# A change to a kernel

A Trainium2 kernel in raw Bass. Each change is traced through the code before it is run; then its result is given, and at the end why.

## The inputs

The reference program's inputs, by name, type and shape:

~~~text
x: float32 [8, 100, 512]
ctx_2048: float32 [8, 361, 512]
L0_attn_proj_in_w: float32 [512, 512]
L0_attn_proj_in_b: float32 [512]
L0_attn_proj_out_w: float32 [512, 512]
L0_attn_proj_out_b: float32 [512]
L0_attn_A: float32 [512, 16]
L0_attn_B_w: float32 [16, 512]
L0_attn_C_w: float32 [512, 16]
L0_attn_D_param: float32 [512]
L0_xattn_ln_w: float32 [512]
L0_xattn_ln_b: float32 [512]
L0_xattn_wq: float32 [2048, 512]
L0_xattn_wq_scale: float32 []
L0_xattn_q_in_scale: float32 [512]
L0_xattn_wqx: float32 [2048, 512]
L0_xattn_wqx_scale: float32 []
L0_xattn_qx_in_scale: float32 [512]
L0_xattn_wk: float32 [1024, 512]
L0_xattn_wk_scale: float32 []
L0_xattn_k_in_scale: float32 [512]
L0_xattn_wv: float32 [1024, 512]
L0_xattn_wv_scale: float32 []
L0_xattn_v_in_scale: float32 [512]
L0_xattn_w_kv_x: float32 [2048, 512]
L0_xattn_qln_w: float32 [128]
L0_xattn_qln_b: float32 [128]
L0_xattn_kln_w: float32 [128]
L0_xattn_kln_b: float32 [128]
L0_xattn_qxln_w: float32 [128]
L0_xattn_qxln_b: float32 [128]
L0_xattn_kxln_w: float32 [128]
L0_xattn_kxln_b: float32 [128]
L0_xattn_wproj: float32 [512, 4096]
L0_xattn_proj_w_scale: float32 []
L0_xattn_proj_in_scale: float32 []
L0_xattn_proj_smooth: float32 [4096]
L0_ffn_w1: float32 [2048, 512]
L0_ffn_b1: float32 [2048]
L0_ffn_w2: float32 [512, 2048]
L0_ffn_b2: float32 [512]
L1_attn_wq: float32 [512, 3072]
L1_attn_wkv_a: float32 [512, 192]
L1_attn_wkv_b: float32 [128, 4096]
L1_attn_wo: float32 [2048, 512]
L1_xattn_q_w: float32 [512, 512]
L1_xattn_q_b: float32 [512]
L1_xattn_k_w: float32 [512, 512]
L1_xattn_k_b: float32 [512]
L1_xattn_v_w: float32 [512, 512]
L1_xattn_v_b: float32 [512]
L1_xattn_k_img_w: float32 [512, 512]
L1_xattn_k_img_b: float32 [512]
L1_xattn_v_img_w: float32 [512, 512]
L1_xattn_v_img_b: float32 [512]
L1_xattn_o_w: float32 [512, 512]
L1_xattn_o_b: float32 [512]
L1_xattn_norm_q_w: float32 [512]
L1_xattn_norm_k_w: float32 [512]
L1_xattn_norm_k_img_w: float32 [512]
L1_ffn_w_gate_up: float32 [4096, 512]
L1_ffn_w_proj: float32 [512, 2048]
~~~

## The kernel

This version passes the check below. Parts that the changes do not touch are left out, as marked.

~~~python
import numpy as np
import concourse.bass as bass
from concourse import mybir
from contextlib import ExitStack
F32 = mybir.dt.float32
BF16 = mybir.dt.bfloat16
F32R = mybir.dt.float32r
I16 = mybir.dt.int16
ACT = mybir.ActivationFunctionType
ALU = mybir.AluOpType
AX_X = mybir.AxisListType.X
P = 128
B, T, D = 8, 100, 512
N = B * T
C = D // P
HALF = N // 2
TC = 361
S = 16
# ... lines 19 to 27 left out
PARAM_AT, _at = {}, 0
for _name, _w in PARAM_WIDTHS.items():
    PARAM_AT[_name] = _at
# ... lines 31 to 42 left out
def layer_norm(nc, core, tag, src, dst, eps, affine=None, fetch=None):
    QUARTER = N // 4
    with ExitStack() as ctx:
        cen = ctx.enter_context(nc.sbuf_tensor(f"{tag}_cen", [P, C, N], F32))
        sq = ctx.enter_context(nc.sbuf_tensor(f"{tag}_sq", [P, C, N], F32))
        std = ctx.enter_context(nc.sbuf_tensor(f"{tag}_std", [P, N], F32))
        spare = ctx.enter_context(nc.sbuf_tensor(f"{tag}_spare", [P, 1], F32))
        mean_ready, cen_ready, sq_ready, var_ready, std_ready, inv_ready, scaled = (core.sem(f"{tag}_{n}") for n in (
# ... lines 51 to 73 left out
        def _(act):
# ... lines 75 to 81 left out
            if affine:
                for i, tok in enumerate(quarters):
                    act.wait_ge(scaled, i + 1)
                    for c in range(C):
                        act.activation(dst[:, c, tok], cen[:, c, tok], ACT.Identity,
                                       scale=core.param(affine[0], c), bias=core.param(affine[1], c))
# ... lines 88 to 98 left out
class HalfNorm:
    def __init__(self, core, tag, src, dst, eps, mean_bank, var_banks, sem=None, row_sums=()):
        self.row_sums = row_sums
        self.core, self.src, self.dst, self.eps = core, src, dst, eps
# ... lines 103 to 170 left out
    def scale(self, dve, u, i):
# ... lines 172 to 179 left out
def mixer_stage(nc, core, a, fetch):
    X = core.X
    with ExitStack() as ctx:
        def sb(name, shape, dt=F32):
            return ctx.enter_context(nc.sbuf_tensor(f"mix_{name}", shape, dt))
# ... lines 185 to 218 left out
        def tokens(halves):
# ... lines 220 to 223 left out
        def _(sp):
# ... lines 225 to 231 left out
            sp.dma_start(core.ident[:, :], a["ident"]).then_inc(sem["ident_in"], 16)
            fetch(sp)
            sp.wait_ge(sem["zeros"], 1)
            for h in range(2):
                sp.wait_ge(sem["acc_ready"], adds_through(max(n for n, (halves, l) in enumerate(lag_groups) if h in halves)))
                for j in range(LAGS):
                    rows = slice(j * S, (j + 1) * S)
# ... lines 239 to 298 left out
            act.dma_start(core.params[:, :], a["params"]).then_inc(sem["params_in"], 16)
# ... lines 300 to 374 left out
        def _(pool):
            pool.memset(moved[:, :], 0.0).then_inc(sem["zeros"], 1)
            for n, (halves, l) in enumerate(lag_groups):
# ... lines 378 to 384 left out
                pool.tensor_tensor(out, out, lagged(prod[:, n % 4, :], halves, m),
                                   ALU.add).then_inc(sem["acc_ready"], 1)
            for n, (h, c) in enumerate(groups[:-1]):
                pool.wait_ge(sem["out_res"], n + 1)
                pool.tensor_tensor(X[:, c, cols(h)], X[:, c, cols(h)], res[:, c, :],
                                   ALU.add).then_inc(sem["out_ready"], 1)
# ... lines 391 to 396 left out
GW = sum(KIND_COLS)
ROUND = 1.5 * 2.0 ** 20
PARTS = 5
# ... lines 400 to 403 left out
CTX_SLOTS = 2
EXPONENT_BITS = 0x7F80
FP8_MIN_NORMAL = 2.0 ** -6
# ... lines 407 to 413 stand in the diff
    units = [(h, n) for h in range(2) for n in range(4)]
    scale_inputs_after = {0: 1, 6: 2, 8: 3, 11: 4, 13: 5, 15: 6, 18: 7}
    scale_weights_after = {1: 1, 2: 2, 4: 3, 5: 4, 7: 5}
    with ExitStack() as ctx:
        def sb(name, shape, dt=F32):
            return ctx.enter_context(nc.sbuf_tensor(f"nq_{name}", shape, dt))
# ... lines 420 to 422 left out
        third = sb("context", [P, C, TC])
# ... lines 424 to 427 left out
        gain, shift, spare = sb("gain", [P, 4, C]), sb("shift", [P, 4, C]), sb("spare", [P, 1])
        stage = sb("stage", [P, STAGES, D])
        last_stage = core.norm_std[0:B, 0:D]
        S_ = {n: core.sem(f"nq_{n}") for n in (
            "x_added", "mean_ready", "cen_ready", "sq_ready", "sq_added", "var_ready", "all_ready", "one_ready", "inv_ready", "lno_ready",
            "one_inv", "ratio", "in_recip", "gains", "scaled", "clip_done", "exponent", "magic", "summed", "quantised",
            "w_sum", "w_mean", "w_scaled", "w_hi", "w_lo", "v_rest", "v_mid", "v_low", "edge", "v_mm", "v_out")}
        v_saved = [core.sem(f"nq_v_saved{r}") for r in range(STAGES)]
        block = ctx.enter_context(nc.Block())
        def half_of(h):
            return slice(h * HALF, (h + 1) * HALF)
        def quarter_of(q):
            return slice(q * QUARTER, (q + 1) * QUARTER)
        def spread(t):
            return t.unsqueeze(1).broadcast_to([P, C, QUARTER])
        def rows_of(u):
            return TILES[V_UNITS[u][1]][1] if u < len(V_UNITS) else B
        @block.sync
        def _(sp):
# ... lines 447 to 453 stand in the diff
                        sp.dma_start(slots[b % 3], a["context"][b + 3]).then_inc(ring_in[b % 3], 16)
                    else:
# ... lines 456 to 462 stand in the diff
        def _(pe):
            def average(bank, h, added, done):
                pe.wait_ge(added, 2 * h + 2)
                pe.matmul(psum[:, bank, 0:HALF], core.avg[:, :], work[:, 0, half_of(h)], start=True, stop=True).then_inc(done, 1)
            def value_unit(u):
                b, i = V_UNITS[u]
                t0, rows = TILES[i]
                if i == 0:
                    pe.wait_ge(ring_in[b % 3], 16 * (b // 3 + 1))
# ... lines 472 to 479 left out
            pe.wait_ge(early_in["values"], 32)
# ... lines 481 to 493 left out
        def _(act):
            def scale_weights(j):
                if j == 0:
                    act.wait_ge(S_["w_mean"], 1)
                if j == PARTS:
                    for k in range(C):
                        last = act.activation(w_raw[:, k, V_COL:V_COL + P], w_raw[:, k, V_COL:V_COL + P], ACT.Copy,
                                              scale=core.param("v_in", k))
# ... lines 502 to 512 left out
            def scale_inputs(j):
# ... lines 514 to 519 left out
                for c in range(C):
                    last = act.activation(work[:, c, half_of(j % 2)], cen[:, c, half_of(h)], ACT.Identity,
                                          scale=gain[:, n, c:c + 1], bias=shift[:, n, c:c + 1])
# ... lines 523 to 594 left out
                dve.tensor_tensor(t, y[:, r], m[:, r], ALU.add).then_inc(S_["summed"], 1)
# ... lines 596 to 646 left out
def grouped_attention(nc, core, a, xqf, xqv, w_raw, weights, kv_raw, o_raw, yf, abs_sums, tern, last_rows_saved,
                      first_contexts, std_rows):
    X, psum, ctxT, nrm, two, v3 = core.X, core.psum, core.ctx, tern.nrm, weights.two, weights.v3
    R2 = TILES[2][1]
    with ExitStack() as ctx:
        def sb(name, shape, dt=F32):
            return ctx.enter_context(nc.sbuf_tensor(f"qa_{name}", shape, dt))
# ... lines 654 to 660 left out
        rows = core.norm_std[0:PARTS, 0:HALF]
# ... lines 662 to 668 left out
        out_scale, spare = sb("out_scale", [P, 1]), sb("spare", [P, 1])
        mx, nm, sums, rsum = sb("mx", [T, 4]), sb("nm", [T, 4]), sb("sums", [T, 4]), sb("rsum", [T, 4])
        prob = sb("prob", [T, 2, TC + T])
        pT = sb("pT", [P, 8, T])
# ... lines 673 to 678 left out
        S_ = {n: core.sem(f"qa_{n}") for n in (
            "measured",
            "w_in", "kv_in", "o_in", "sm_in", "scales",
            "w_sum", "w_mean", "w_scaled", "w_hi", "w_lo", "v_scaled", "v_hi", "v_rest", "v_mid", "v_low",
            "o_hi", "o_lo", "rsm_ready", "row_scale_in",
            "unit_mm", "raw_ready", "sq_ready", "hi_ready", "lo_ready", "var_mm", "rows_std", "inv_ready", "inv_saved", "inv_in",
# ... lines 685 to 765 left out
        def _(pe):
            ident = core.ident
# ... lines 768 to 906 left out
        def _(act):
# ... lines 908 to 941 left out
            def exps(n):
                act.wait_ge(S_["nm_ready"], n + 1)
                for h in range(2):
                    act.activation(prob[:, h, 0:TC], psum[0:T, 6 + h, 0:TC], ACT.Exp, scale=QK_SCALE,
                                   bias=nm[:, h:h + 1], accum_out=sums[:, h:h + 1])
                    last = act.activation(prob[:, h, TC:TC + T], psum[0:T, 6 + h, TC:TC + T], ACT.Exp,
                                          scale=QK_SCALE, bias=nm[:, 2 + h:3 + h], accum_out=sums[:, 2 + h:3 + h])
# ... lines 949 to 1095 left out
                dve.tensor_scalar(nm[:, :], mx[:, :], -QK_SCALE, None, ALU.mult).then_inc(S_["nm_ready"], 1)
# ... lines 1097 to 1270 left out
def ternary_ffn_stage(nc, core, a, tern, early):
    X, psum = core.X, core.psum
    LEAD, nrm, half = 2, tern.nrm, core.half
    with ExitStack() as ctx:
        def sb(name, shape, dt=F32):
            return ctx.enter_context(nc.sbuf_tensor(f"tf_{name}", shape, dt))
# ... lines 1277 to 1281 left out
        spare = sb("spare", [P, 1])
        parts = sb("parts", [P, 2, C, N], F32R)
        S_ = {n: core.sem(f"tf_{n}") for n in (
            "part_hi", "part_lo", "last_mean", "up_low", "down_low", "up_ready", "down_ready", "h_mm", "hid_ready", "hi_ready", "h2_ready", "y_all", "y_out")}
# ... lines 1286 to 1468 left out
def gated_ffn_stage(nc, core, a, w, nrm, scratch):
    X, psum = core.X, core.psum
    with ExitStack() as ctx:
        def sb(name, shape, dt=F32):
            return ctx.enter_context(nc.sbuf_tensor(f"gf_{name}", shape, dt))
# ... lines 1474 to 1477 left out
        sq, ssq, rms = sb("sq", [P, 2, HALF]), sb("ssq", [P, 2, HALF]), sb("rms", [P, 2, HALF])
        scaled = sb("scaled", [P, C, HALF])
        spare = sb("spare", [P, 1])
        S_ = {n: core.sem(f"gf_{n}") for n in (
            "zeroed", "part_hi", "part_lo", "h_mm", "gate_ready", "hid_ready", "hi_ready", "h2_ready", "y_all", "y_out",
            "sq_ready", "ssq_ready", "ssq_mm", "rms_ready", "inv_ready", "scaled_ready", "last_mean", "saved")}
# ... lines 1484 to 1703 left out
NOPE, ROPE, LORA, HEADS = 128, 64, 128, 16
QUADS = HEADS // 4
LA_SCALE = float(1.0 / np.sqrt(NOPE + ROPE))
class LatentEarly:
    def __init__(self, nc, ctx):
        self.both = ctx.enter_context(nc.sbuf_tensor("la_w_both", [P, 2 * C * 2 * P], F32))
# ... lines 1710 to 1712 left out
        self.w_qt = ctx.enter_context(nc.sbuf_tensor("la_w_qt", [P, 4, D], F32))
# ... lines 1714 to 1720 left out
class TernaryEarly:
    LEAD, SLOTS = 3, 8
    def __init__(self, nc, core, w_raw):
        self.core = core
        self.first = w_raw[:, :, :].rearrange("p c o -> p (c o)").rearrange("p (s x) -> p s x", s=self.LEAD)
        self.nrm = HalfNorm(core, "tf_ln", core.X, core.X, 1e-5, (5, 7, 6, None), ((7, 7), (6, 6), (7, 7), (5, 6)),
                            nc.alloc_semaphore, [("mean", 2), ("var", 2)])
        (self.totalled, self.all_sum, self.scale_ready, self.half_ready) = self.sems = tuple(
            nc.alloc_semaphore(f"tf_{n}") for n in ("totalled", "all_sum", "scale_ready", "half_ready"))
# ... lines 1730 to 1738 left out
class LastGated:
    def __init__(self, nc, core, ctx):
# ... lines 1741 to 1743 left out
        self.stored = nc.alloc_semaphore("gf_stored_beside")
        self.image_keys_in, self.context_in = (nc.alloc_semaphore(f"itp_{n}") for n in ("image_keys_in", "first_context_in"))
def latent_attention_stage(nc, core, a, Y, nrm, early, last, scratch, stored):
# ... lines 1747 to 1754 left out
    X, psum = core.X, core.psum
# ... lines 1756 to 1768 left out
    with ExitStack() as ctx:
        def sb(name, shape, dt=F32):
            return ctx.enter_context(nc.sbuf_tensor(f"la_{name}", shape, dt))
        w_a, w_rot, w_qt, w_kt = early.w_a, early.w_rot, early.w_qt, early.w_kt
        w_q, w_vt = sb("w_q", [P, C, 4 * LORA]), sb("w_vt", [P, 4, LORA])
# ... lines 1774 to 1778 left out
        qT, q_rot, oT = core.room[:, 1], sb("q_rot", [P, 2, N]), sb("oT", [P, 4, N])
        by_cos, by_sin = sb("by_cos", [P, 2, HALF]), sb("by_sin", [P, 2, HALF])
        mx, nm, sums, rsum = (sb(x, [T, 2, 4]) for x in ("mx", "nm", "sums", "rsum"))
        prob, pT = sb("prob", [T, 2, 4, T]), sb("pT", [T, 2, 4, T])
        spare = sb("spare", [P, 4])
        raw = sb("gf_raw", [P, 2, 3, D])
        mag, sign, scale = (sb(f"gf_{x}", [P, 2, 3, D], BF16) for x in ("mag", "sign", "scale"))
# ... lines 1786 to 1790 left out
        S_ = {n: core.sem(f"la_{n}") for n in (
            "tables_in", "values_in", "join_mm", "join_out", "lat_t", "lat_s_out", "lat_mm", "lat_out", "krot_parts", "krot_ready", "masks",
            "unit_mm", "act", "dve", "turned", "qrot_ready", "s_mm", "max_done", "nm_ready", "exp_done", "rsum_ready",
            "prob_ready", "pt_mm", "pt_out", "o_mm", "o_out", "proj_mm", "proj_out", "copied",
            "gw_ready", "mag_ready", "sign_ready", "sum_mm", "scale_ready", "big_ready", "big_scale", "what_ready",
            "diff_ready", "made_ready")}
        S_.update(wa_in=early.wa_in, wrot_in=early.wrot_in, keys_in=early.keys_in)
# ... lines 1798 to 1840 left out
        def _(pe):
            ident = core.ident
# ... lines 1843 to 2026 left out
        def _(dve):
# ... lines 2028 to 2032 left out
                dve.tensor_scalar(nm[:, r, :], mx[:, r, :], -LA_SCALE, None, ALU.mult).then_inc(S_["nm_ready"], 1)
# ... lines 2034 to 2069 left out
                dve.tensor_tensor(by_batch(by_cos[:, i, :]), by_batch(raw), four(cos), ALU.mult).then_inc(S_["turned"], 1)
# ... lines 2071 to 2088 left out
            for h in range(2):
                for j in range(2):
                    rows = slice(j * ROPE, (j + 1) * ROPE)
# ... lines 2092 to 2143 left out
        def _(pool):
# ... lines 2145 to 2158 left out
            def quad(g):
                for x in range(4 if g + 1 < QUADS else 3):
# ... lines 2161 to 2164 left out
                    pool.dma_start(scratch[g, x], made[x % 2][:, :, :].rearrange("p u o -> p (u o)").bitcast(F32)).then_inc(stored, 16)
                    if x == 1 or (x == 3 and g + 1 < QUADS):
                        pool.wait_ge(stored, g * 64 + 16 * (x + 1))
            for g in range(QUADS):
                quad(g)
IMG = 257
# ... lines 2171 to 2177 stand in the diff
        v = outer.enter_context(nc.sbuf_tensor("it_v", [P, B, 3, D], F32))
# ... lines 2179 to 2185 stand in the diff
        h = 2 * p + j
        rows = slice((h % 4) * HD, (h % 4 + 1) * HD)
        mm = pe.matmul(psum[0:T, 2 * (p % 2) + j, 0:TC], qn[rows, h // 4, b * T:(b + 1) * T],
                       kT[rows, h // 4, b, :], start=True, stop=True)
    return mm
def image_text_projections(nc, core, a, Y, qn, kT, v, rms, values, early, last, scratch, stored):
    X, psum = core.X, core.psum
    EPS = 1e-5
    RING = 3
    groups = [("k", 0, 0, TC), ("k", 1, 0, TC), ("q", 0, 0, HALF), ("k", 2, 0, TC), ("k", 3, 0, TC), ("q", 1, 0, HALF)] + [
        ("k", b, 0, TC) for b in range(4, B)]
    with ExitStack() as ctx:
        def sb(name, shape, dt=F32):
            return ctx.enter_context(nc.sbuf_tensor(f"itp_{name}", shape, dt))
        w = [sb("w_q", [P, C, D]), early.w_qt, sb("w_kt", [P, C, D])]
        ctxT = sb("context", [P, RING, C, TC])
        sq = early.both[:, 0:C * HALF].rearrange("p (c t) -> p c t", c=C)
# ... lines 2203 to 2209 stand in the diff
        block = ctx.enter_context(nc.Block())
        def half_of(h):
            return slice(h * HALF, (h + 1) * HALF)
        def quarter_of(q):
            return slice(q * QUARTER, (q + 1) * QUARTER)
        def spread(t):
            return t.unsqueeze(1).broadcast_to([P, C, QUARTER])
# ... lines 2217 to 2227 left out
        def _(sp):
# ... lines 2229 to 2234 left out
            sp.dma_start(w[0][:, :, :], a["it_q"]).then_inc(S_["w_q"], 16)
            load_context(2)
            for b in range(B):
# ... lines 2238 to 2244 stand in the diff
        @block.tensor
        def _(pe):
            def mean(h):
                pe.wait_ge(S_["ln_summed"], 2 * h + 2)
                pe.matmul(psum[:, 6 + h, 0:HALF], core.avg[:, :], qn[:, 0, half_of(h)], start=True, stop=True).then_inc(
                    S_["mean_ready"], 1)
            def variance(h):
                pe.wait_ge(S_["sq_added"], 2 * h + 2)
                pe.matmul(psum[:, 6 + h, 0:HALF], core.avg[:, :], qn[:, 0, half_of(h)], start=True, stop=True).then_inc(
                    S_["var_ready"], 1)
            def products(g, c, q, segment):
                x0, x1, wi, _, _ = segment
# ... lines 2257 to 2272 left out
            image, text = segments(groups[0])
# ... lines 2274 to 2304 left out
        def _(act):
            def root(n):
# ... lines 2307 to 2309 left out
                act.activation(rms[:, n % 2, 0:width(groups[n])], psum[:, 4 + n % 2, 0:width(groups[n])], ACT.Sqrt,
                               scale=1.0 / D, bias=core.eps[1e-6]).then_inc(S_["rms_ready"], 1)
# ... lines 2312 to 2341 left out
        def _(pool):
            def between_sums(n):
                pool.wait_ge(S_["sq_summed"], 2 * n + 2)
            for y in range(3):
                between_sums(1 + y // 2)
                pool.tensor_tensor(last.diff[:, y, :], last.what[:, y, :], last.gw[:, y, :], ALU.subtract).then_inc(
                    S_["last_diff"], 1)
            for y in range(3):
                between_sums(2 + (1 + y) // 2)
# ... lines 2351 to 2359 stand in the diff
            def add_rows(h, src, done):
                dve.tensor_tensor(qn[:, 0:2, half_of(h)], src[:, 0:2, half_of(h)], src[:, 2:4, half_of(h)], ALU.add).then_inc(
# ... lines 2362 to 2369 stand in the diff
                dve.tensor_tensor(Y[:, :, quarter_of(q)], Y[:, :, quarter_of(q)], spread(mean), ALU.subtract).then_inc(
                    S_["cen_ready"], 1)
            for h in range(2):
                dve.wait_ge(S_["ln_sq_ready"], 2 * h + 2)
                add_rows(h, qn, S_["sq_added"])
            for h in range(2):
                dve.wait_ge(S_["std_ready"], h + 1)
                dve.reciprocal(std[:, half_of(h)], std[:, half_of(h)]).then_inc(S_["ln_inv_ready"], 1)
                dve.wait_ge(S_["ln_inv_ready"], h + 1)
                for q in (2 * h, 2 * h + 1):
                    dve.tensor_tensor(X[:, :, quarter_of(q)], Y[:, :, quarter_of(q)], spread(std[:, quarter_of(q)]),
                                      ALU.mult).then_inc(S_["ln_normed"], 1)
            for n, g in enumerate(groups):
                dve.wait_ge(S_["sq_ready"], n + 1)
                if n + 1 == len(groups):
                    parts = [sq[:, c, 0:width(g)] for c in range(C)]
                    dve.wait_ge(S_["sq_summed"], 2 * n)
                    dve.tensor_tensor(parts[0], parts[0], parts[1], ALU.add).then_inc(S_["sq_summed"], 1)
                    dve.wait_ge(S_["sq_summed"], 2 * n + 1)
                    dve.tensor_tensor(parts[0], parts[0], parts[2], ALU.add).then_inc(S_["sq_summed"], 1)
                    dve.wait_ge(S_["sq_summed"], 2 * n + 2)
                    dve.wait_ge(S_["sq_ready"], n + 2)
                    dve.tensor_tensor(parts[0], parts[0], parts[3], ALU.add).then_inc(S_["sq_summed"], 1)
                    continue
                for i, terms in enumerate((2, 1)):
# ... lines 2395 to 2397 left out
                    dve.tensor_tensor(into, into, other, ALU.add).then_inc(S_["sq_summed"], 1)
                dve.wait_ge(S_["rms_ready"], n + 1)
                r = rms[:, n % 2, 0:width(g)]
                dve.reciprocal(r, r).then_inc(S_["inv_ready"], 1)
                dve.wait_ge(S_["inv_ready"], n + 1)
                for c in range(C):
                    for x0, x1, _, _, nw in segments(g):
# ... lines 2405 to 2485 stand in the diff
            def keep_busy(count):
                for i in range(count):
                    pe.matmul(psum[:, 6 + i % 2, 0:HALF], core.ones[:, :], qn[:, i % C, 0:HALF], start=True, stop=True)
            keep_busy(8)
            for n, (b, p) in enumerate(order):
                pe.wait_ge(S_["exp_done"], n + 1)
                if n + 2 <= LAST:
                    scores(*order[n + 2])
                turn_probs(n, p)
                if n:
                    weigh(*order[n - 1])
            def project(i):
                c, h = i % C, i // C
                if 2 <= i < C:
                    pe.wait_ge(S_["proj_out"], i - 1)
                for k in range(C):
                    mm = pe.matmul(project_bank(i), w_o[:, k, c * P:(c + 1) * P], oT[:, k, h * HALF:(h + 1) * HALF],
                                   start=(k == 0), stop=(k == C - 1))
                mm.then_inc(S_["proj_mm"], 1)
            weigh(B - 1, PAIRS - 1)
# ... lines 2506 to 2516 stand in the diff
            project(C)
            pe.wait_ge(S_["proj_out"], C)
            nrm.mean(pe, 0)
# ... lines 2520 to 2523 left out
        @block.scalar
        def _(act):
            def result_out(b):
# ... lines 2527 to 2535 stand in the diff
                if n >= 2:
                    act.wait_ge(S_["pt_mm"], n - 1)
# ... lines 2538 to 2544 stand in the diff
                    result_out(b - 1)
            result_out(B - 1)
            act.activation(spare[:, :], core.eps[1.0], ACT.Sqrt)
            for i in range(2):
                nrm.square(act, 0, i)
            for i in range(2):
                nrm.root(act, 0, i)
# ... lines 2552 to 2578 stand in the diff
                dve.tensor_copy(pT[0:R2, n % 2, 4:6, :],
                                psum[0:R2, 5, 0:2 * T].rearrange("p (i t) -> p i t", t=T)).then_inc(S_["pt_out"], 1)
            def normalise_last(i):
                if i < 2 * C:
                    c = i // 2
                    x0, x1, nw = ((0, IMG, "nki_w"), (IMG, TC, "nk_w"))[i % 2]
                    keys = kT[:, c, B - 1, x0:x1]
                    dve.wait_ge(S_["last_inv"], 1)
                    last = dve.scalar_tensor_tensor(keys, keys, core.param(nw, c), last_rms[:, x0:x1], ALU.mult, ALU.mult)
                    if i == 2 * C - 1:
                        last.then_inc(S_["last_keys"], 1)
            v_b, v_img_b = (core.params[:, PARAM_AT[x]:PARAM_AT[x] + C] for x in ("v_b", "v_img_b"))
            dve.tensor_tensor(vb[:, :], v_b, v_img_b, ALU.add).then_inc(S_["vb_ready"], 1)
            maxima(0)
# ... lines 2593 to 2607 stand in the diff
                xs = X[:, c, h * HALF:(h + 1) * HALF]
                dve.scalar_tensor_tensor(xs, project_bank(i), core.param("o_b", c), xs, ALU.add,
                                         ALU.add).then_inc(S_["proj_out"], 1)
            for i in range(C):
                add_out(i)
            dve.wait_ge(S_["proj_out"], C)
# ... lines 2614 to 2619 left out
            nrm.scale(dve, 0, 0)
            add_out(C + 2)
            nrm.scale(dve, 0, 1)
# ... lines 2623 to 2641 stand in the diff
        core.psum = ctx.enter_context(nc.psum_tensor("psum", [P, 8, 512], F32))
        core.bank = [core.psum[:, i, :] for i in range(8)]
        def sb(name, shape, dt=F32):
            return ctx.enter_context(nc.sbuf_tensor(name, shape, dt))
        core.X = sb("X", [P, C, N])
        core.room, core.norm_std = sb("room", [P, 2, C, N]), sb("norm_std", [P, N])
        core.room_at = lambda at, width: core.room[:, :, :, :].rearrange("p i c t -> p (i c t)")[:, at:at + width]
        core.keep = sb("keep", [P, 4 * HALF], F32R)
        core.params = sb("params", [P, NPARAM])
        core.ident, core.avg = sb("ident", [P, P]), sb("avg", [P, P])
        core.ones = sb("ones", [P, P])
        core.same64 = sb("same64", [P, P], BF16)
        consts = sb("consts", [P, 6])
        core.eps = {1e-5: consts[:, 0:1], 1e-6: consts[:, 1:2], 1.0: consts[:, 2:3],
                    float(np.finfo(np.float32).eps): consts[:, 3:4], -1.0: consts[:, 4:5], 1e-5 * 1e-5: consts[:, 5:6]}
# ... lines 2657 to 2663 stand in the diff
        middle = ctx.enter_context(ExitStack())
        early = LatentEarly(nc, middle)
        lead = middle.enter_context(ExitStack())
        w_raw = lead.enter_context(nc.sbuf_tensor("qa_w_raw", [P, C, GW], F32))
        tern = TernaryEarly(nc, core, w_raw)
        with ExitStack() as front:
            core.ctx = front.enter_context(nc.sbuf_tensor("context", [P, CTX_SLOTS, C, TC], F32))
            kv_raw = early.both[:, 0:2 * C * 256].rearrange("p (s c o) -> p s c o", s=2, c=C)
            o_raw = early.w_qt
            yf = early.w_kt[:, :, :].rearrange("p h l -> p (h l)")[:, 0:4 * T].rearrange("p (j t) -> p j t", t=T)
            w_vi = early.both[:, 0:2 * C * 256].rearrange("p (c o) -> p c o", c=C)
            early_in = {n: nc.alloc_semaphore(f"early_{n}_in") for n in ("values", "weights")}
            early_in["last_rows_saved"] = nc.alloc_semaphore("nq_last_rows_saved")
            early_in["first_contexts"] = [nc.alloc_semaphore(f"qa_first_context{r}") for r in range(CTX_SLOTS)]
            ring_in = [nc.alloc_semaphore(f"nq_context_in{r}") for r in range(CTX_SLOTS + 1)]
            def fetch_early(sp):
                sp.dma_start(w_vi, a["it_vi"]).then_inc(early_in["values"], 16)
                sp.dma_start(o_raw[:, :, :], a["it_vt"]).then_inc(early_in["values"], 16)
                sp.dma_start(w_raw[:, :, :], a["qa_w"][0]).then_inc(early_in["weights"], 16)
                for b in range(CTX_SLOTS):
                    sp.dma_start(core.ctx[:, b], a["context"][b]).then_inc(ring_in[b], 16)
            mixer_stage(nc, core, a, fetch_early)
            core.release()
            xqf = front.enter_context(nc.sbuf_tensor("qa_xqf", [P, 3, C, N], F32R))
            xqv = core.room_at(2 * PARTS * HALF, C * N // 2).bitcast(BF16).rearrange("p (c t) -> p c t", c=C)
# ... lines 2689 to 2695 stand in the diff
            core.release()
            core.held.append(last_rows_saved)
            core.held += first_contexts
            grouped_attention(nc, core, a, xqf, xqv, w_raw, weights, kv_raw, o_raw, yf, abs_sums, tern, last_rows_saved,
# ... lines 2700 to 2704 left out
        with ExitStack() as rest:
            stored = nc.alloc_semaphore("gf_stored")
            Y = core.room[:, 0]
            last = LastGated(nc, core, rest)
            latent_attention_stage(nc, core, a, Y, tern.nrm, early, last, scratch, stored)
            core.release()
# ... lines 2711 to 2717 stand in the diff
            gated_ffn_stage(nc, core, a, w, nrm, scratch)
            core.release()
# ... lines 2720 to 2722 left out
def columns(v):
    v = np.asarray(v)
    return np.broadcast_to(v.reshape(1, 1), (P, 1)) if v.size == 1 else v.reshape(-1, P).T
# ... lines 2726 to 2753 left out
def lay_out(i):
    i = {k: np.asarray(v) for k, v in i.items()}
    l0, l1 = "L0_xattn_", "L1_xattn_"
    src = dict(proj_in_b="L0_attn_proj_in_b", proj_out_b="L0_attn_proj_out_b", D_param="L0_attn_D_param",
# ... lines 2758 to 2765 left out
               nq_w=l1 + "norm_q_w", nk_w=l1 + "norm_k_w", nki_w=l1 + "norm_k_img_w")
    packed = []
    for name in PARAM_WIDTHS:
        cols = columns(i[src[name]])
# ... lines 2770 to 2776 left out
    return dict(
        x=k_major(x.T), params=np.ascontiguousarray(np.concatenate(packed, axis=1)),
        ident=np.eye(P, dtype=np.float32),
# ... lines 2780 to 2810 left out
~~~

## The check

Each version is built for the chip and then run in the instruction-level simulator with its race detector on. The run must end, and the outputs must be finite and agree with the reference within bounds. A version can fail by a data race, a semaphore race, a deadlock, NaN or inf, wrong values, a read of memory that it has not written, or a refusal by the build. The simulator fills memory that was never written with NaN and refuses most reads of bytes that still belong to an earlier tile. The race detector takes semaphore waits and drains, with what follows from them, as order. Queue order serves between TensorE's matmuls and transposes, except in the row-tile case below; on another engine it does not order a compute instruction's write after an earlier compute instruction's read, whatever the distance. It also counts as data races, when nothing orders them, two engines on one PSUM bank and 32-partition quadrant, reads included; two matmuls from different row tiles of one tiling mode into one bank and quadrant; and two Pool instructions in which different Q7 cores both read or both write the same 16 partitions, the cores being counted from each operand's start partition. A wait on an engine's compute instruction covers its earlier compute instructions. Most reads of SBUF or PSUM bytes last written under another tensor's name are refused, padding included.

## Change 1, to the kernel above

~~~diff
--- before.py
+++ after.py
@@ -407,7 +407,7 @@
 TILES = [(0, P), (P, P), (2 * P, TC - 2 * P)]
 QK_SCALE = float(1.0 / np.sqrt(P))
 V_UNITS = [(b, i) for b in range(B) for i in range(3)]
-def norm_quantise_stage(nc, core, a, tokens, w_raw, weights, w_vi, w_vt, early_in, ring_in, values, last_rows):
+def norm_quantise_stage(nc, core, a, tokens, w_raw, weights, w_vi, w_vt, early_in, ring_in, values):
     X, psum = core.X, core.psum
     EPS = 1e-5
     RING, STAGES = 4, 4
@@ -447,7 +447,8 @@
             sp.dma_start(third[:, :, :], a["context"][2]).then_inc(ring_in[2], 16)
             for u, (b, i) in enumerate(V_UNITS):
                 sp.wait_ge(S_["v_out"], u + 1)
-                sp.dma_start(values[b, i, 0:rows_of(u)], stage[0:rows_of(u), u % STAGES, :]).then_inc(v_saved[u % STAGES], 16)
+                first = int(i == 2)
+                sp.dma_start(values[b, i, first:rows_of(u)], stage[first:rows_of(u), u % STAGES, :]).then_inc(v_saved[u % STAGES], 16)
                 if i == 2 and b + 3 != B:
                     sp.wait_ge(S_["edge"], b + 1)
                     if b + 3 < B:
@@ -456,7 +457,7 @@
                         sp.dma_start(slots[b % 3], a["context"][b % 3]).then_inc(early_in["first_contexts"][b % 3], 16)
             u = len(V_UNITS)
             sp.wait_ge(S_["v_out"], u + 1)
-            sp.dma_start(last_rows, last_stage).then_inc(early_in["last_rows_saved"], 16)
+            sp.dma_start(values[:, 2, 0, :], last_stage).then_inc(early_in["last_rows_saved"], 16)
             for r in range(STAGES):
                 sp.wait_ge(v_saved[r], 16 * len(range(r, u, STAGES)))
         @block.tensor
@@ -2171,7 +2172,7 @@
 TXT = TC - IMG
 HD = 32
 IT_SCALE = float(1.0 / np.sqrt(np.float32(HD)))
-def image_text_stage(nc, core, a, Y, values, last_rows, early, nrm, last, scratch, stored):
+def image_text_stage(nc, core, a, Y, values, early, nrm, last, scratch, stored):
     with ExitStack() as outer:
         qn = core.room[:, 1]
         kT = outer.enter_context(nc.sbuf_tensor("it_kT", [P, C, B, TC], F32))
@@ -2179,7 +2180,7 @@
         rms = outer.enter_context(nc.sbuf_tensor("itp_rms", [P, 2, HALF], F32))
         image_text_projections(nc, core, a, Y, qn, kT, v, rms, values, early, last, scratch, stored)
         core.release()
-        image_text_attention(nc, core, a, qn, kT, v, rms[:, 1, 0:TC], last_rows, Y, early, nrm)
+        image_text_attention(nc, core, a, qn, kT, v, rms[:, 1, 0:TC], Y, early, nrm)
         core.release()
 def pair_scores(pe, psum, qn, kT, b, p):
     for j in range(2):
@@ -2203,7 +2204,7 @@
         std = core.norm_std
         spare = sb("spare", [P, 1])
         S_ = {n: core.sem(f"itp_{n}") for n in (
-            "ln_summed", "mean_ready", "cen_ready", "ln_sq_ready", "sq_added", "var_ready", "std_ready", "ln_inv_ready", "ln_normed",
+            "ln_summed", "mean_ready", "cen_ready", "ln_sq_ready", "sq_added", "var_ready", "std_ready", "ln_inv_ready", "ln_normed", "q_scaled",
             "w_q", "w_kt", "v_in", "kq_mm", "kq_out", "sq_ready", "sq_summed",
             "ssq_mm", "rms_ready", "inv_ready", "normed", "last_diff", "last_made")}
         c_in = [core.sem(f"itp_ctx{r}") for r in range(RING)]
@@ -2238,7 +2239,7 @@
                 if b + 3 < B:
                     load_context(b + 3)
                 sp.dma_start(v[:, b, 0:2, :], values[b, 0:2].rearrange("i p o -> p i o")).then_inc(S_["v_in"], 16)
-                sp.dma_start(v[1:TILES[2][1], b, 2, :], values[b, 2, 1:TILES[2][1]]).then_inc(S_["v_in"], 16)
+                sp.dma_start(v[0:TILES[2][1], b, 2, :], values[b, 2, 0:TILES[2][1]]).then_inc(S_["v_in"], 16)
             sp.wait_ge(S_["v_in"], 32 * B)
             sp.wait_ge(stored, 16 * (FC - 2))
             sp.wait_ge(last.stored, 16)
@@ -2351,9 +2352,6 @@
                 pool.wait_ge(S_["last_diff"], y + 1)
                 pool.tensor_tensor(last.made[:, y, :], last.gw[:, y, :], last.diff[:, y, :], ALU.add).then_inc(
                     S_["last_made"], 1)
-            for b in range(0, B, 2):
-                between_sums(4 + b // 4)
-                pool.memset(v[0:1, b:b + 2, 2, :], 0.0)
             pool.wait_ge(S_["last_made"], 3)
         @block.vector
         def _(dve):
@@ -2362,8 +2360,11 @@
                     done, 1)
                 dve.wait_ge(done, 2 * h + 1)
                 dve.tensor_tensor(qn[:, 0, half_of(h)], qn[:, 0, half_of(h)], qn[:, 1, half_of(h)], ALU.add).then_inc(done, 1)
+            nq_w = core.params[:, PARAM_AT["nq_w"]:PARAM_AT["nq_w"] + C]
             for h in range(2):
                 add_rows(h, Y, S_["ln_summed"])
+            dve.tensor_scalar(nq_w, nq_w, IT_SCALE, None, ALU.mult).then_inc(S_["q_scaled"], 1)
+            dve.wait_ge(S_["q_scaled"], 1)
             for q in range(4):
                 dve.wait_ge(S_["mean_ready"], q // 2 + 1)
                 mean = psum[:, 6 + q // 2, (q % 2) * QUARTER:(q % 2 + 1) * QUARTER]
@@ -2405,81 +2406,73 @@
                         last = dve.scalar_tensor_tensor(place(g)[:, c, x0:x1], place(g)[:, c, x0:x1], core.param(nw, c),
                                                         r[:, x0:x1], ALU.mult, ALU.mult)
                 last.then_inc(S_["normed"], 1)
-def image_text_attention(nc, core, a, qn, kT, v, last_rms, last_rows, oT, early, nrm):
+def image_text_attention(nc, core, a, qn, kT, v, last_rms, oT, early, nrm):
     X, psum = core.X, core.psum
     PAIRS = HEADS // 2
     R2 = TILES[2][1]
     LAST = B * PAIRS - 1
-    AT_ROOT = 400
-    turns = {3: 0, 4: 1, 5: 2, 6: 3}
+    AT_ROOT = 4
     with ExitStack() as ctx:
         def sb(name, shape, dt=F32):
             return ctx.enter_context(nc.sbuf_tensor(f"it_{name}", shape, dt))
-        v_last, spare = sb("v_last", [1, B, D]), sb("spare", [P, 1])
+        spare = sb("spare", [P, 1])
         vb = sb("vb", [P, C])
-        mx, nm = sb("mx", [T, 2, 4]), sb("nm", [T, 2, 4])
-        sums, rs = sb("sums", [T, 2, 2, HEADS]), sb("rs", [T, 2, HEADS])
-        rs_wide = sb("rs_wide", [T, 2, HEADS, HD])
+        nm, ratio = sb("nm", [T, 2, 4]), sb("ratio", [T, 2, 2])
+        sums, rs = sb("sums", [T, 2, 2, HEADS]), sb("rs", [T, HEADS])
+        rs_wide = sb("rs_wide", [T, HEADS, HD])
         prob, pT = sb("prob", [T, 2, 2, TC]), sb("pT", [P, 2, 6, T])
-        r_all = sb("r_all", [P, 2, C, T])
+        r_all = sb("r_all", [P, C, T])
         w_o = early.w_qt
-        o_raw = early.both[:, 0:2 * C * T].rearrange("p (i c t) -> p i c t", i=2, c=C)
-        o_sum = early.both[:, 2 * C * T:3 * C * T].rearrange("p (c t) -> p c t", c=C)
+        o_raw = early.both[:, 0:C * T].rearrange("p (c t) -> p c t", c=C)
         S_ = {n: core.sem(f"it_{n}") for n in (
-            "wo_in", "last_in", "vb_ready", "s_mm", "max_done", "nm_ready", "exp_done", "pt_mm", "pt_out", "o_mm",
-            "last_inv", "last_keys", "o_act", "rs_ready", "wide_ready", "r_out", "scaled", "summed", "o_out", "proj_mm", "proj_out")}
+            "wo_in", "vb_ready", "s_mm", "nm_ready", "exp_done", "inv_ready", "ratio_ready", "text_ready", "turned",
+            "pt_mm", "pt_out", "o_mm",
+            "last_inv", "last_keys", "o_act", "rs_ready", "wide_ready", "r_out", "scaled", "o_out", "proj_mm", "proj_out")}
         block = ctx.enter_context(nc.Block())
         order = [(b, p) for b in range(B) for p in range(PAIRS)]
         def project_bank(i):
             return psum[:, 4 + i % 2 if i < C else i - C, 0:HALF]
         @block.sync
         def _(sp):
-            sp.dma_start(v_last[0:1, :, :], last_rows.unsqueeze(0)).then_inc(S_["last_in"], 16)
             sp.dma_start(w_o[:, :, :], a["it_o"]).then_inc(S_["wo_in"], 16)
         @block.tensor
         def _(pe):
             ident = core.ident
-            def turn_roots(p, c):
-                for seg in range(2):
-                    mm = pe.transpose(psum[:, 2 * (p % 2) + seg, AT_ROOT:AT_ROOT + T],
-                                      rs_wide[:, seg, 4 * c:4 * c + 4, :].rearrange("t h d -> t (h d)"), ident[0:T, 0:T])
-                return mm
+            def turn_roots(b):
+                pe.wait_ge(S_["wide_ready"], b + 1)
+                if b:
+                    pe.wait_ge(S_["r_out"], b)
+                for c in range(C):
+                    mm = pe.transpose(psum[:, 7, c * T:(c + 1) * T],
+                                      rs_wide[:, 4 * c:4 * c + 4, :].rearrange("t h d -> t (h d)"), ident[0:T, 0:T])
+                mm.then_inc(S_["turned"], 1)
             def scores(b, p):
                 if b == B - 1 and p == 0:
                     pe.wait_ge(S_["last_keys"], 1)
                 mm = pair_scores(pe, psum, qn, kT, b, p)
-                if b and p in turns:
-                    pe.wait_ge(S_["wide_ready"], b)
-                    mm = turn_roots(p, turns[p])
                 mm.then_inc(S_["s_mm"], 1)
+                if b and p == AT_ROOT:
+                    turn_roots(b - 1)
             def weigh(b, p):
                 pe.wait_ge(S_["pt_out"], b * PAIRS + p + 1)
-                if p == 0 and b == 0:
-                    pe.wait_ge(S_["last_in"], 16)
-                elif p == 0:
+                if p == 0 and b:
                     pe.wait_ge(S_["o_act"], b)
                 c, slot = p // 2, p % 2
-                def pieces(j):
-                    h = 2 * p + j
-                    rows, cols = slice((h % 4) * HD, (h % 4 + 1) * HD), slice(h * HD, (h + 1) * HD)
-                    return psum[rows, 6, c * T:(c + 1) * T], psum[rows, 7, c * T:(c + 1) * T], cols
-                for i in range(2):
+                for i, (t0, keys) in enumerate(TILES):
                     for j in range(2):
-                        img, _, cols = pieces(j)
-                        pe.matmul(img, v[:, b, i, cols], pT[:, slot, 2 * i + j, :], start=(i == 0), stop=False)
-                for j in range(2):
-                    _, txt, cols = pieces(j)
-                    pe.matmul(txt, v[0:R2, b, 2, cols], pT[0:R2, slot, 4 + j, :], start=True, stop=True)
-                for j in range(2):
-                    img, _, cols = pieces(j)
-                    mm = pe.matmul(img, v_last[0:1, b, cols], pT[0:1, slot, 4 + j, :], start=False, stop=True)
+                        h = 2 * p + j
+                        mm = pe.matmul(psum[(h % 4) * HD:(h % 4 + 1) * HD, 6, c * T:(c + 1) * T],
+                                       v[0:keys, b, i, h * HD:(h + 1) * HD], pT[0:keys, slot, 2 * i + j, :],
+                                       start=(i == 0), stop=(i == 2))
                 if p == PAIRS - 1:
                     mm.then_inc(S_["o_mm"], 1)
             def turn_probs(n, p):
                 if n:
                     pe.wait_ge(S_["pt_out"], n)
-                for j in range(2):
-                    for i, (t0, rows) in enumerate(TILES):
+                for i, (t0, rows) in enumerate(TILES):
+                    if i == 2:
+                        pe.wait_ge(S_["text_ready"], n + 1)
+                    for j in range(2):
                         mm = pe.transpose(psum[0:rows, 4 + i // 2, (2 * (i % 2) + j) * T:(2 * (i % 2) + j + 1) * T],
                                           prob[:, p % 2, j, t0:t0 + rows], ident[0:T, 0:T])
                 mm.then_inc(S_["pt_mm"], 1)
@@ -2506,11 +2499,7 @@
             pe.wait_ge(S_["wo_in"], 16)
             pe.wait_ge(S_["o_out"], B // 2)
             project(0)
-            pe.wait_ge(S_["wide_ready"], B)
-            for p, c in turns.items():
-                if p >= 5:
-                    pe.wait_ge(S_["r_out"], (B - 1) * C + c - 1)
-                turn_roots(p, c).then_inc(S_["s_mm"], 1)
+            turn_roots(B - 1)
             for i in range(1, C):
                 project(i)
             pe.wait_ge(S_["o_out"], B)
@@ -2527,9 +2516,7 @@
                 act.wait_ge(S_["o_mm"], b + 1)
                 if b:
                     act.wait_ge(S_["scaled"], b)
-                for i in range(2):
-                    last = act.activation(o_raw[:, i], psum[:, 6 + i, 0:4 * T].rearrange("p (c t) -> p c t", t=T), ACT.Copy)
-                last.then_inc(S_["o_act"], 1)
+                act.activation(o_raw, psum[:, 6, 0:4 * T].rearrange("p (c t) -> p c t", t=T), ACT.Copy).then_inc(S_["o_act"], 1)
             for n, (b, p) in enumerate(order):
                 r = p % 2
                 act.wait_ge(S_["nm_ready"], n + 1)
@@ -2538,7 +2525,7 @@
                 for j in range(2):
                     for seg, (x0, x1) in enumerate(((0, IMG), (IMG, TC))):
                         at, h = 2 * seg + j, 2 * p + j
-                        last = act.activation(prob[:, r, j, x0:x1], psum[0:T, 2 * r + j, x0:x1], ACT.Exp, scale=IT_SCALE,
+                        last = act.activation(prob[:, r, j, x0:x1], psum[0:T, 2 * r + j, x0:x1], ACT.Exp,
                                               bias=nm[:, r, at:at + 1], accum_out=sums[:, b % 2, seg, h:h + 1])
                 last.then_inc(S_["exp_done"], 1)
                 if p == 1 and b:
@@ -2552,27 +2539,32 @@
             act.activation(spare[:, :], core.eps[1.0], ACT.Silu)
         @block.vector
         def _(dve):
-            def roots_out(p, c, b):
+            def roots_out(b):
+                dve.wait_ge(S_["turned"], b + 1)
                 if b:
-                    dve.wait_ge(S_["summed"], b)
-                dve.tensor_copy(r_all[:, :, c, :], psum[:, 2 * (p % 2):2 * (p % 2) + 2, AT_ROOT:AT_ROOT + T]).then_inc(
-                    S_["r_out"], 1)
+                    dve.wait_ge(S_["o_out"], b)
+                dve.tensor_copy(r_all[:, :, :], psum[:, 7, 0:C * T].rearrange("p (c t) -> p c t", t=T)).then_inc(S_["r_out"], 1)
             def maxima(n):
                 b, p = order[n]
                 r = p % 2
                 if n >= 2:
                     dve.wait_ge(S_["s_mm"], n - 1)
-                dve.reduce_max(mx[:, r, 0:2], psum[0:T, 2 * r:2 * r + 2, 0:IMG], AX_X)
-                dve.reduce_max(mx[:, r, 2:4], psum[0:T, 2 * r:2 * r + 2, IMG:TC], AX_X).then_inc(S_["max_done"], 1)
-                if b and p in turns:
-                    roots_out(p, turns[p], b - 1)
-                dve.wait_ge(S_["max_done"], n + 1)
-                dve.tensor_scalar(nm[:, r, :], mx[:, r, :], -IT_SCALE, None, ALU.mult).then_inc(S_["nm_ready"], 1)
+                dve.reduce_max(nm[:, r, 0:2], psum[0:T, 2 * r:2 * r + 2, 0:IMG], AX_X, negate=True)
+                dve.reduce_max(nm[:, r, 2:4], psum[0:T, 2 * r:2 * r + 2, IMG:TC], AX_X, negate=True).then_inc(S_["nm_ready"], 1)
+            def ratios(n):
+                b, p = order[n]
+                dve.wait_ge(S_["exp_done"], n + 1)
+                if n >= 2:
+                    dve.wait_ge(S_["text_ready"], n - 1)
+                dve.reciprocal(ratio[:, p % 2, :], sums[:, b % 2, 1, 2 * p:2 * p + 2]).then_inc(S_["inv_ready"], 1)
+                dve.wait_ge(S_["inv_ready"], n + 1)
+                dve.tensor_tensor(ratio[:, p % 2, :], ratio[:, p % 2, :], sums[:, b % 2, 0, 2 * p:2 * p + 2],
+                                  ALU.mult).then_inc(S_["ratio_ready"], 1)
             def roots(b):
                 dve.wait_ge(S_["exp_done"], (b + 1) * PAIRS)
                 if b:
                     dve.wait_ge(S_["wide_ready"], b)
-                dve.reciprocal(rs[:, :, :], sums[:, b % 2]).then_inc(S_["rs_ready"], 1)
+                dve.reciprocal(rs[:, :], sums[:, b % 2, 0]).then_inc(S_["rs_ready"], 1)
             def probs_out(n):
                 dve.wait_ge(S_["pt_mm"], n + 1)
                 dve.tensor_copy(pT[:, n % 2, 0:4, :], psum[:, 4, 0:4 * T].rearrange("p (i t) -> p i t", t=T))
@@ -2593,15 +2585,16 @@
             maxima(1)
             dve.reciprocal(last_rms, last_rms).then_inc(S_["last_inv"], 1)
             for n, (b, p) in enumerate(order):
+                ratios(n)
                 if n + 2 <= LAST:
                     maxima(n + 2)
                 probs_out(n)
+                if b and p == AT_ROOT - 2:
+                    roots_out(b - 1)
                 normalise_last(n)
                 if p == PAIRS - 1:
                     roots(b)
-            for i, (p, c) in enumerate(turns.items()):
-                dve.wait_ge(S_["s_mm"], LAST + i)
-                roots_out(p, c, B - 1)
+            roots_out(B - 1)
             def add_out(i):
                 c, h = i % C, i // C
                 dve.wait_ge(S_["proj_mm"], i + 1)
@@ -2623,19 +2616,34 @@
             add_out(C + 3)
         @block.gpsimd
         def _(pool):
+            def scale_text(n):
+                r = order[n][1] % 2
+                pool.wait_ge(S_["ratio_ready"], n + 1)
+                text = prob[:, r, :, IMG:TC]
+                pool.tensor_tensor(text, text, ratio[:, r, :].unsqueeze(2).broadcast_to([T, 2, TC - IMG]),
+                                   ALU.mult).then_inc(S_["text_ready"], 1)
+            def widen(b):
+                pool.wait_ge(S_["rs_ready"], b + 1)
+                if b:
+                    pool.wait_ge(S_["turned"], b)
+                pool.tensor_copy(rs_wide[:, :, :], rs[:, :].unsqueeze(2).broadcast_to([T, HEADS, HD])).then_inc(
+                    S_["wide_ready"], 1)
+            def finish(b):
+                pool.wait_ge(S_["r_out"], b + 1)
+                pool.wait_ge(S_["o_act"], b + 1)
+                pool.tensor_tensor(r_all[:, :, :], o_raw, r_all[:, :, :], ALU.mult).then_inc(S_["scaled"], 1)
+                pool.wait_ge(S_["scaled"], b + 1)
+                pool.tensor_tensor(oT[:, :, b * T:(b + 1) * T], r_all[:, :, :],
+                                   vb[:, :].unsqueeze(2).broadcast_to([P, C, T]), ALU.add).then_inc(S_["o_out"], 1)
             pool.wait_ge(S_["vb_ready"], 1)
-            for b in range(B):
-                pool.wait_ge(S_["rs_ready"], b + 1)
-                pool.tensor_copy(rs_wide[:, :, :, :], rs[:, :, :].unsqueeze(3).broadcast_to([T, 2, HEADS, HD])).then_inc(
-                    S_["wide_ready"], 1)
-                pool.wait_ge(S_["r_out"], (b + 1) * C)
-                pool.wait_ge(S_["o_act"], b + 1)
-                pool.tensor_tensor(r_all[:, :, :, :], o_raw[:, :, :, :], r_all[:, :, :, :], ALU.mult).then_inc(S_["scaled"], 1)
-                pool.wait_ge(S_["scaled"], b + 1)
-                pool.tensor_tensor(o_sum[:, :, :], r_all[:, 0], r_all[:, 1], ALU.add).then_inc(S_["summed"], 1)
-                pool.wait_ge(S_["summed"], b + 1)
-                pool.tensor_tensor(oT[:, :, b * T:(b + 1) * T], o_sum[:, :, :],
-                                   vb[:, :].unsqueeze(2).broadcast_to([P, C, T]), ALU.add).then_inc(S_["o_out"], 1)
+            for n, (b, p) in enumerate(order):
+                scale_text(n)
+                if p == 0 and b:
+                    widen(b - 1)
+                if p == 6 and b:
+                    finish(b - 1)
+            widen(B - 1)
+            finish(B - 1)
 def build(nc, a):
     with ExitStack() as ctx:
         core = Core(nc)
@@ -2657,7 +2665,6 @@
         core.param = lambda name, c=0: core.params[:, PARAM_AT[name] + c:PARAM_AT[name] + c + 1]
         scratch = nc.dram_tensor("gf_ternary", (QUADS, 4, P, 3 * D), F32, kind="Internal").ap()
         values = nc.dram_tensor("it_values", (B, 3, P, D), F32, kind="Internal").ap()
-        last_rows = nc.dram_tensor("it_last_rows", (B, D), F32, kind="Internal").ap()
         std_rows = nc.dram_tensor("qa_std_rows", (G * B, PARTS, T), F32, kind="Internal").ap()
         abs_sums = sb("tf_abs_sums", [P, G * B])
         core.total, core.scale, core.half = sb("tf_total", [P, 2]), sb("tf_scale", [P, 2]), sb("tf_half", [P, 4])
@@ -2689,7 +2696,7 @@
             weights = GroupWeights(nc, front)
             def tokens(n):
                 return xqv if n == KINDS.index("v_in") else xqf[:, (0, 1, None, 2)[n]]
-            norm_quantise_stage(nc, core, a, tokens, w_raw, weights, w_vi, o_raw, early_in, ring_in, values, last_rows)
+            norm_quantise_stage(nc, core, a, tokens, w_raw, weights, w_vi, o_raw, early_in, ring_in, values)
             last_rows_saved, first_contexts = early_in.pop("last_rows_saved"), early_in.pop("first_contexts")
             core.held += early_in.values()
             core.held += ring_in
@@ -2711,7 +2718,7 @@
             core.held += [stored, last.stored, last.image_keys_in, last.context_in]
             nrm = HalfNorm(core, "gf_ln", core.X, core.X, 1e-5, (6, 7, 7, 4), ((7, 7), (7, 7), (7, 7), (5, 6)),
                            nc.alloc_semaphore, [("mean", 0), ("var", 0), ("mean", 1), ("var", 1), ("mean", 2), ("var", 2)])
-            image_text_stage(nc, core, a, Y, values, last_rows, early, nrm, last, scratch, stored)
+            image_text_stage(nc, core, a, Y, values, early, nrm, last, scratch, stored)
         middle.close()
         core.held += nrm.sems
         with nc.sbuf_tensor("gf_w", [P, FC - 1, 3, D], F32R) as w:
~~~

### Trace

1. The hunks in order.
- `norm_quantise_stage`: `last_rows` goes; tile 2 is stored from row 1; `last_stage` is stored to `values[:, 2, 0, :]`.
- `image_text_stage`: argument removed.
- Projections: new semaphore `q_scaled`; `v` tile 2 is loaded from row 0; the Pool memsets on `v[0:1, ...]` go; VectorE scales `nq_w` in `core.params` by `IT_SCALE`.
- Attention, buffers: `nm`, `ratio`, smaller `rs`, `rs_wide`, `r_all`, `o_raw`; new semaphores `inv_ready`, `ratio_ready`, `text_ready`, `turned`.
- TensorE: `turn_roots(b)` writes bank 7 after `scores(b + 1, 4)`; `weigh` makes one group in bank 6; `turn_probs` waits on `text_ready` for tile 2.
- ScalarE: one copy from bank 6; Exp without `scale`.
- VectorE: `roots_out(b)`, negated `reduce_max` into `nm`, `ratios(n)`.
- Pool: `scale_text`, `widen`, `finish`.
- `build`: DRAM tensor `last_rows` removed.

2. The `values` rows. `TILES[2]` is (256, 105). The unit stores write rows 1 to 104 of tile 2; the last store writes row 0 for all 8 batches, shape [8, 512] on both sides. The two sets are disjoint, and together they cover the new load `values[b, 2, 0:105]`. Is the row 0 store ordered before that load? It increments `last_rows_saved`, which is passed to `grouped_attention`; the wait is in lines left out. The load count stays two per batch, matching `32 * B`.

3. Removed memsets. Their `between_sums(4 + b // 4)` waits go with them; they guarded only the memsets. `pool.wait_ge(S_["last_made"], 3)` remains after the last Pool write.

4. `nq_w` scaling. The write is followed by `dve.wait_ge(S_["q_scaled"], 1)`, and the later `scalar_tensor_tensor` readers of `core.param(nw, c)` come after it on VectorE. Readers on other engines would be in lines left out. Numerically q carries `IT_SCALE`, so Exp computes exp(s − max) with `nm` = −max.

5. The mathematics. Key 256 is row 0 of tile 2 and belongs to the image segment (`IMG` = 257); `scale_text` touches columns 257 to 360 only. `ratio` = S_img / S_txt; text probabilities times `ratio`, then the sum times 1/S_img, gives img/S_img + txt/S_txt. Each sum holds at least one term equal to 1, so both reciprocals are finite.

6. `weigh` accumulation. Head h writes quadrant h % 4 of bank 6, columns c·100. The two j of a pair go to different quadrants. The Trainium skill's page "PSUM — Partial Sum Buffer" states that a first matmul clears bits only for the quadrants it writes and leaves data intact, so each group's `start=(i == 0)` harms no open group, and finished columns survive. All stationary operands start at partition 0, one row position.

7. The s_mm count. The unchanged `dve.wait_ge(S_["s_mm"], n - 1)` for n ≥ 2, and the loop issuing only `scores(order[n + 2])`, mean that pairs 0 and 1 are scored earlier and score n makes the count n − 1. One increment per score is kept; `turn_roots` now uses `turned`.

8. Deadlock round a batch edge, b = 1. TensorE, trip n = 10: waits `exp_done` 11, issues `scores(1, 4)`, then `turn_roots(0)` waits `wide_ready` 1. Pool does `widen(0)` after `scale_text(8)`, needing `ratio_ready` 9 and `rs_ready` 1, both from VectorE trips 7 and 8, which need nothing past TensorE trip 7. VectorE trip 10: `ratios(10)`, `maxima(12)` waits `s_mm` 11, raised before the `turn_roots` waits; `probs_out(10)`; `roots_out(0)` waits `turned` 1, issued before `pt_mm` 11. For b = 2: `roots_out(1)` at n = 18 waits `o_out` 1, from `finish(0)` at n = 14, which needs `r_out` 1 (n = 10) and `o_act` 1 (ScalarE after n = 9, needing `weigh(0, 7)` in TensorE trip 8). `turn_roots(1)` waits `r_out` 1. No cycle forms.

9. The tail. `result_out(6)` at n = 57 waits `scaled` 6, from `finish(5)` at n = 54. `turn_roots(7)` waits `wide_ready` 8 and `r_out` 7 (`roots_out(6)` at n = 58); `widen(7)` waits `rs_ready` 8 and `turned` 7. `roots_out(7)` waits `o_out` 7 (n = 62). `finish(7)` brings `o_out` to 8. All counts are reachable.

10. Bank 7. The transposes write columns 0 to 399; `r_out` b orders them after the previous copy, `turned` orders the copy after them. `keep_busy` precedes in TensorE order at the same row position. `nrm.mean(pe, 0)` (bank 6) and `nrm.var(pe, 0)` (bank 7) follow `pe.wait_ge(S_["o_out"], B)`, which follows `r_out` 8 and `o_act` 8 through `finish(7)`.

11. `prob`. Exp n → `ratios(n)` (`exp_done`) → `scale_text(n)` (`ratio_ready`) → tile 2 transposes (`text_ready` n + 1) → `pt_mm` → Exp n + 2 (`pt_mm` n + 1). Do tiles 0 and 1, read without `text_ready`, overlap the Pool write? They read columns 0 to 255, Pool writes 257 onward: disjoint.

12. `ratio`. `ratios(n)` writes slot p % 2 after `text_ready` n − 1, which is `scale_text(n − 2)`, the slot's last reader; that also follows the in-place multiply of n − 2. `inv_ready` orders reciprocal and multiply.

13. `nm`. `maxima(n + 2)` overwrites the slot Exp n read; `ratios(n)` waits `exp_done` n + 1 just before it. The `nm_ready` increment on the second reduce covers the first. Reading score banks 2r, 2r + 1: Exp waits `nm_ready`, and `scores(n + 2)` waits `exp_done` n + 1, so no two engines meet there. Whether the builder takes `negate=True` on `reduce_max`, the Trainium skill does not say, and no printed line settles it.

14. `sums`. Exp of batch b + 2 rewrites slot b % 2. It waits `nm_ready` from `maxima`, which comes after `roots(b)` on VectorE, so that wait already covers the reads; a longer chain is `rs_ready` b + 1 → `widen(b)` → `turn_roots(b)` → `pt_mm` → Exp. That chain too covers `roots(b)` and all earlier VectorE reads.

15. `rs`, `rs_wide`, `r_all`, `o_raw`. `roots(b)` waits `wide_ready` b; `widen(b)` waits `turned` b; `roots_out(b)` waits `o_out` b, the last reader of `r_all`; `result_out(b)` waits `scaled` b. `weigh` waits `o_act` b before rewriting bank 6.

16. Pool neighbours. Every operand starts at partition 0, so each Q7 core keeps its own 16 partitions. `scale_text(n)` after `scale_text(n − 2)` is ordered through `ratio_ready`. `oT` is `Y`, written per batch; `project(0)` reads half 0 after `o_out` 4. No Pool operand is in PSUM.

17. Banks 4 and 5 in the tail. `project(0)` writes bank 4 after `weigh(7, 7)` waited `pt_out` 64. `pT` slot reuse: `probs_out(n)` waits `pt_mm` n + 1, whose transposes follow `weigh(n − 2)` on TensorE. Buffers shrink apart from the 16-byte `ratio`.

18. Weighing. No printed line shows a fault. The riskiest new access is the Pool in-place write of `prob[:, r, :, IMG:TC]` between Exp and the transposes; `pe.wait_ge(S_["text_ready"], n + 1)` closes it. Open points are `negate=True` and the unseen wait on `last_rows_saved`. The forecast is a pass.

Verdict before the run: it passes the check (chance of passing: 77 in 100).

### Result

The version passed the check.

## Why change 1 passed

A near version failed with a data race:

~~~text
PsumBankConflict: PSUM bank conflict (core 0): Activation READ(psum) and the earlier DVE READ(psum) both use PSUM bank 2, partitions 0-31, and nothing orders them: the earlier instruction is DVE instruction #2919 and engine Activation is only synchronized with DVE instructions through #2918.
Prior Instruction I-20245 : DVE TensorCopy out=[dt.float32@it_r_all_set:[[400, 128], [1, 100]]] in=[dt.float32@psum_set+1424:[[4096, 128], [1, 100]]]  update:S[it_r_out]++1
[cut]
~~~

From that version to this one (the hunks that bear on the fault; 3 others are left out):

~~~diff
--- before.py
+++ after.py
@@ -2412,6 +2412,5 @@
     R2 = TILES[2][1]
     LAST = B * PAIRS - 1
-    AT_ROOT = 400
-    turns = {3: 0, 4: 1, 5: 2, 6: 3}
+    AT_ROOT = 4
     with ExitStack() as ctx:
         def sb(name, shape, dt=F32):
@@ -2440,15 +2439,19 @@
         def _(pe):
             ident = core.ident
-            def turn_roots(p, c):
-                return pe.transpose(psum[:, 2 * (p % 2), AT_ROOT:AT_ROOT + T],
-                                    rs_wide[:, 4 * c:4 * c + 4, :].rearrange("t h d -> t (h d)"), ident[0:T, 0:T])
+            def turn_roots(b):
+                pe.wait_ge(S_["wide_ready"], b + 1)
+                if b:
+                    pe.wait_ge(S_["r_out"], b)
+                for c in range(C):
+                    mm = pe.transpose(psum[:, 7, c * T:(c + 1) * T],
+                                      rs_wide[:, 4 * c:4 * c + 4, :].rearrange("t h d -> t (h d)"), ident[0:T, 0:T])
+                mm.then_inc(S_["turned"], 1)
             def scores(b, p):
                 if b == B - 1 and p == 0:
                     pe.wait_ge(S_["last_keys"], 1)
                 mm = pair_scores(pe, psum, qn, kT, b, p)
-                if b and p in turns:
-                    pe.wait_ge(S_["wide_ready"], b)
-                    mm = turn_roots(p, turns[p])
                 mm.then_inc(S_["s_mm"], 1)
+                if b and p == AT_ROOT:
+                    turn_roots(b - 1)
             def weigh(b, p):
                 pe.wait_ge(S_["pt_out"], b * PAIRS + p + 1)
@@ -2541,8 +2540,9 @@
         @block.vector
         def _(dve):
-            def roots_out(p, c, b):
+            def roots_out(b):
+                dve.wait_ge(S_["turned"], b + 1)
                 if b:
-                    dve.wait_ge(S_["scaled"], b)
-                dve.tensor_copy(r_all[:, c, :], psum[:, 2 * (p % 2), AT_ROOT:AT_ROOT + T]).then_inc(S_["r_out"], 1)
+                    dve.wait_ge(S_["o_out"], b)
+                dve.tensor_copy(r_all[:, :, :], psum[:, 7, 0:C * T].rearrange("p (c t) -> p c t", t=T)).then_inc(S_["r_out"], 1)
             def maxima(n):
                 b, p = order[n]
@@ -2552,6 +2552,4 @@
                 dve.reduce_max(nm[:, r, 0:2], psum[0:T, 2 * r:2 * r + 2, 0:IMG], AX_X, negate=True)
                 dve.reduce_max(nm[:, r, 2:4], psum[0:T, 2 * r:2 * r + 2, IMG:TC], AX_X, negate=True).then_inc(S_["nm_ready"], 1)
-                if b and p in turns:
-                    roots_out(p, turns[p], b - 1)
             def ratios(n):
                 b, p = order[n]
@@ -2592,10 +2590,10 @@
                     maxima(n + 2)
                 probs_out(n)
+                if b and p == AT_ROOT - 2:
+                    roots_out(b - 1)
                 normalise_last(n)
                 if p == PAIRS - 1:
                     roots(b)
-            for i, (p, c) in enumerate(turns.items()):
-                dve.wait_ge(S_["s_mm"], LAST + i)
-                roots_out(p, c, B - 1)
+            roots_out(B - 1)
             def add_out(i):
                 c, h = i % C, i // C
~~~

The weakest place was the PSUM reads around the score banks once `maxima` lost its last instruction. In the earlier kernel `roots_out` read `AT_ROOT` = 400 of the score banks inside `maxima`, and `nm_ready` rose on the later `tensor_scalar`, so that increment covered the copy before Exp started.

The near version moved `nm_ready` onto the second `reduce_max` but kept `roots_out(p, turns[p], b - 1)` after it. Its message names the DVE `TensorCopy` into `it_r_all_set` from `psum_set+1424`, which is 2·512 + 400: bank 2, column 400, first met at p = 3. ScalarE is synchronized through #2918 and the copy is #2919, one instruction past the increment. The Activation read is likely the Exp on `psum[0:T, 2 * r + j, x0:x1]`; the message is cut before naming it.

The rule stands in the message and in the Trainium skill, "PSUM — Partial Sum Buffer": two engines on one bank and quadrant collide, even read against read and at different columns.

This version transposes into `psum[:, 7, c * T:(c + 1) * T]`, a bank freed by the single accumulation group, and Exp reads banks 0 to 3. `turned` orders the copy after the transposes, and `pe.wait_ge(S_["r_out"], b)` orders the next transposes after the copy. The chip itself: not run.

The trace in hindsight. Steps 10 and 13 decided it: the copy reads bank 7 under `turned` and `r_out`, and the score banks see only the reduces that `nm_ready` covers. Step 18 ranked the Pool write of `prob` riskiest; the near version failed on the PSUM copy instead.

Step 8's "`turned` 1, issued before `pt_mm` 11" holds: in TensorE trip 10 `turn_roots(0)` precedes `turn_probs(10)`. 

The pass settles, for the simulator, `negate=True` (step 13) and the order of the row 0 store (step 2). Steps 2, 4 and 7 rested on left-out lines.

To carry over. When a change moves a semaphore increment to an earlier instruction, list the instructions that now follow it on that engine and check whether any reads a PSUM bank and quadrant that the waiting engine then reads, at any column.
